# A change to a kernel

A Trainium2 kernel in raw Bass. Each change is traced through the code before it is run; then its result is given, and at the end why.

## The inputs

The reference program's inputs, by name, type and shape:

~~~text
x: float32 [8, 256, 128]
ctx_768: float32 [8, 256, 96]
L0_xattn_Wq: float32 [128, 128]
L0_xattn_Wk: float32 [128, 96]
L0_xattn_Wv: float32 [128, 96]
L0_xattn_Wo: float32 [128, 128]
L0_ffn_gate_w: float32 [128, 8]
L0_ffn_gate_b: float32 [8]
L0_ffn_sw1: float32 [1, 128, 256]
L0_ffn_sb1: float32 [1, 256]
L0_ffn_sw2: float32 [1, 128, 128]
L0_ffn_sb2: float32 [1, 128]
L0_ffn_rw1: float32 [8, 128, 256]
L0_ffn_rb1: float32 [8, 256]
L0_ffn_rw2: float32 [8, 128, 128]
L0_ffn_rb2: float32 [8, 128]
~~~

## The kernel

This version passes the check below.

~~~python
from contextlib import ExitStack
import concourse.bass as bass
from concourse import mybir
F32 = mybir.dt.float32
F32R = mybir.dt.float32r
ALU = mybir.AluOpType
ACT = mybir.ActivationFunctionType
X = mybir.AxisListType.X
P = 128
EPS = 1e-5
def xattn_moe_kernel(nc, x, ctx, wq, wk, wv, wo, gate_w, gate_b, sw1, sb1, sw2, sb2, rw1, rb1, rw2, rb2, out):
    B, S, D = x.shape
    DC = ctx.shape[2]
    E = rw1.shape[0]
    NX = E + 1
    FF = rw2.shape[1]
    IB = S // P
    CB = 2
    TC = CB * IB
    N = TC * P
    C = B // CB
    assert D == P and FF == P and N == 512 and NX % 3 == 0
    with ExitStack() as stack:
        def sb(name, shape, dt=F32):
            return stack.enter_context(nc.sbuf_tensor(name, shape, dt))
        def sem(name):
            return stack.enter_context(nc.semaphore(name))
        bank = [stack.enter_context(nc.psum_tensor(f"bank{i}", [P, 512], F32)) for i in range(8)]
        x_sb = sb("x_sb", [P, B * IB, D])
        ctx_sb = sb("ctx_sb", [P, B * IB, DC])
        wq_sb, wk_sb, wv_sb, wo_sb = sb("wq_sb", [P, D]), sb("wk_sb", [P, DC]), sb("wv_sb", [P, DC]), sb("wo_sb", [P, D])
        w1_sb = sb("w1_sb", [P, NX, 2 * FF])
        w2_sb = sb("w2_sb", [P, NX, D])
        b1_rows = sb("b1_rows", [NX, 2 * FF])
        b2_rows = sb("b2_rows", [P, D])
        sb2_col = sb("sb2_col", [P, 1])
        gate_w_sb = sb("gate_w_sb", [P, P])
        gate_b_col = sb("gate_b_col", [P, 1])
        ident = sb("ident", [P, P])
        mean_of_partitions = sb("mean_of_partitions", [P, P])
        minus_half = sb("minus_half", [P, 8])
        descending = sb("descending", [P, E])
        pick_f = sb("pick_f", [P, E, P])
        pick = sb("pick", [P, E, P], F32R)
        wo_t = sb("wo_t", [P, D])
        qk_w = sb("qk_w", [P, DC])
        vo_w = sb("vo_w", [DC, D])
        b1_cols = sb("b1_cols", [P, 2, NX])
        w1_head, w1_rest = sb("w1_head", [P, NX, 2 * FF], F32R), sb("w1_rest", [P, NX, 2 * FF], F32R)
        w2_head, w2_rest = sb("w2_head", [P, NX, D], F32R), sb("w2_rest", [P, NX, D], F32R)
        b2_head, b2_rest = sb("b2_head", [P, D], F32R), sb("b2_rest", [P, D], F32R)
        gate_head, gate_rest = sb("gate_head", [P, P], F32R), sb("gate_rest", [P, P], F32R)
        ln_stats = sb("ln_stats", [P, 2, TC, 6])
        ln_mv = sb("ln_mv", [P, 2, TC, 2])
        ln_veps = sb("ln_veps", [P, 2, TC])
        ln_rstd = sb("ln_rstd", [P, 2, TC])
        xn = sb("xn", [P, 2, TC, D])
        xn_t = sb("xn_t", [P, N])
        ctx_t = sb("ctx_t", [DC, N])
        t_sb = sb("t_sb", [DC, N])
        v_sb = sb("v_sb", [P, C, TC, D])
        sim_sq = sb("sim_sq", [P, CB])
        row_max = sb("row_max", [P, CB, IB])
        sim_stats = sb("sim_stats", [P, CB, 6])
        sim_mv = sb("sim_mv", [P, CB, 2])
        sim_avg = sb("sim_avg", [P, CB, 2])
        sim_veps = sb("sim_veps", [P, CB])
        sim_r = sb("sim_r", [P, CB])
        neg_max = sb("neg_max", [P, CB, IB])
        prob = sb("prob", [P, CB, IB, S])
        row_sum = sb("row_sum", [P, CB, IB])
        row_inv = sb("row_inv", [P, CB, IB])
        prob_t = sb("prob_t", [P, CB, IB, S])
        x1 = sb("x1", [P, B * IB, D])
        logits_t = sb("logits_t", [E, N])
        logits = sb("logits", [P, TC, E])
        g_sum, g_inv = sb("g_sum", [P, TC]), sb("g_inv", [P, TC])
        g_z, g_exp, g_p = sb("g_z", [P, TC, E]), sb("g_exp", [P, TC, E]), sb("g_p", [P, TC, E])
        g_best = [sb(f"g_best{k}", [P, TC]) for k in range(2)]
        g_first = [sb(f"g_first{k}", [P, TC]) for k in range(2)]
        g_eq = [sb(f"g_eq{k}", [P, TC, E]) for k in range(2)]
        g_rank = [sb(f"g_rank{k}", [P, TC, E]) for k in range(2)]
        g_hot = [sb(f"g_hot{k}", [P, TC, E]) for k in range(2)]
        g_left, g_mask, g_cw = sb("g_left", [P, TC, E]), sb("g_mask", [P, TC, E]), sb("g_cw", [P, TC, E])
        cw_parts = sb("cw_parts", [P, TC, 2, E])
        x2_head = sb("x2_head", [P, C, N], F32R)
        x2_rest = sb("x2_rest", [P, C, N], F32R)
        cw_t = sb("cw_t", [P, C, N], F32R)
        silu = sb("silu", [P, 3, N])
        act = sb("act", [P, 3, N])
        act_head = sb("act_head", [P, 3, N], F32R)
        act_rest = sb("act_rest", [P, 3, N], F32R)
        out_t = sb("out_t", [P, N])
        x_in = [sem(f"x_in{c}") for c in range(C)]
        ctx_in = [sem(f"ctx_in{c}") for c in range(C)]
        attn_w_in, ffn_w_in, small_in, stored = sem("attn_w_in"), sem("ffn_w_in"), sem("small_in"), sem("stored")
        ident_ready, consts_ready, pool_order = sem("ident_ready"), sem("consts_ready"), sem("pool_order")
        w_heads, w_rests = sem("w_heads"), sem("w_rests")
        setup_ps, setup_sb = sem("setup_ps"), sem("setup_sb")
        dve_order = sem("dve_order")
        ln_var, ln_r, xn_ready = [sem("ln1_var"), sem("ln2_var")], [sem("ln1_r"), sem("ln2_r")], [sem("xn1_ready"), sem("xn2_ready")]
        xnt_ps, xnt_sb, ctxt_ps, ctxt_sb = sem("xnt_ps"), sem("xnt_sb"), sem("ctxt_ps"), sem("ctxt_sb")
        t_ps, t_ready, v_ps, v_ready = sem("t_ps"), sem("t_ready"), sem("v_ps"), sem("v_ready")
        sim_ps, simstat_sb, simavg_ps, simavg_sb = sem("sim_ps"), sem("simstat_sb"), sem("simavg_ps"), sem("simavg_sb")
        simvar_sb, simr_sb, negmax_sb = sem("simvar_sb"), sem("simr_sb"), sem("negmax_sb")
        prob_sb, probt_ps, probt_sb, attn_ps, x1_ready = sem("prob_sb"), sem("probt_ps"), sem("probt_sb"), sem("attn_ps"), sem("x1_ready")
        x2t_ps, x2_head_sb, x2_rest_sb = sem("x2t_ps"), sem("x2_head_sb"), sem("x2_rest_sb")
        lgt_ps, lgt_sb, lg_ps, lg_sb = sem("lgt_ps"), sem("lgt_sb"), sem("lg_ps"), sem("lg_sb")
        mask_sb = sem("mask_sb")
        gz_sb, gexp_sb, cw_sb, cwt_ps, cwt_sb = sem("gz_sb"), sem("gexp_sb"), sem("cw_sb"), sem("cwt_ps"), sem("cwt_sb")
        a_ps, b_ps, cw_ps, silu_sb, scaled_sb = sem("a_ps"), sem("b_ps"), sem("cw_ps"), sem("silu_sb"), sem("scaled_sb")
        act_sb, head_sb, rest_sb, y_ps = sem("act_sb"), sem("head_sb"), sem("rest_sb"), sem("y_ps")
        out_ps, outt_sb, tok_ps, final_sb = sem("out_ps"), sem("outt_sb"), sem("tok_ps"), sem("final_sb")
        x_dram = x.rearrange("b (p i) d -> p b i d", i=IB)
        ctx_dram = ctx.rearrange("b (p i) d -> p b i d", i=IB)
        out_dram = out.rearrange("(c b) (p i) d -> c p b (i d)", i=IB, b=CB)
        def tiles(c):
            return slice(TC * c, TC * (c + 1))
        def per_token(v, shape):
            return v.unsqueeze(2).broadcast_to(shape)
        HID, CW_B, OUT_B, PROB, LATE = bank[0:3], bank[3], bank[4], bank[5:7], bank[7]
        def early(c):
            return bank[3:5] if c == 1 else PROB
        GROUPS = [(0, 1), (1, 3), (3, 6), (6, NX)]
        ORDER_OF_SPLITS = 2
        def splits_for(e):
            return ORDER_OF_SPLITS + 2 * (1 + next(g for g, (lo, hi) in enumerate(GROUPS) if lo <= e < hi))
        def split_list():
            yield gate_head[:, :], gate_rest[:, :], gate_w_sb[:, :]
            yield b2_head[:, :], b2_rest[:, :], b2_rows[:, :]
            for lo, hi in GROUPS:
                yield w1_head[:, lo:hi, :], w1_rest[:, lo:hi, :], w1_sb[:, lo:hi, :]
                yield w2_head[:, lo:hi, :], w2_rest[:, lo:hi, :], w2_sb[:, lo:hi, :]
        PE_AT = {"transpose_inputs": (-6, 4), "project": (-5, 4), "scores": (-4, 4), "scores_average": (-1, 3),
                 "transpose_prob": (1, 4), "attend": (2, 4), "transpose_x2": (5, 3), "router": (6, 3),
                 "transpose_logits": (7, 3), "transpose_cw": (10, 3)}
        ACT_AT = {"input_copies": (-5, 0), "projection_copies": (-4, 0), "exponentials": (0, 2), "prob_copies": (2, 0),
                  "x2_heads": (5, 2), "logits_bias": (6, 2), "logits_copy": (7, 2), "router_exp": (9, 2), "cw_copy": (10, 2)}
        DVE_AT = {"first_statistics": (-9, 2), "first_normalise": (-8, 2), "statistics_0": (-3, 2), "statistics_1": (-2, 2),
                  "variance": (-1, 0), "scale": (-1, 2), "residual": (3, 2), "second_normalise": (4, 2), "x2_rests": (5, 2),
                  "router_logits": (7, 2), "router_select": (8, 2), "router_weights": (9, 2)}
        POOL_AT = {"first_rstd": (-8, 0), "scores_rstd": (-1, 0), "second_rstd": (4, 0)}
        def due(table, n, place):
            return [(piece, c) for piece, (slot, where) in table.items() for c in range(C)
                    if where == place and (c - 1) * NX + slot == n]
        block = stack.enter_context(nc.Block())
        @block.sync
        def _(sp):
            def load_x(c):
                sp.dma_start(x_sb[:, tiles(c), :].rearrange("p (b i) d -> p b i d", i=IB),
                             x_dram[:, CB * c:CB * (c + 1)]).then_inc(x_in[c], 16)
            def load_ctx(c):
                sp.dma_start(ctx_sb[:, tiles(c), :].rearrange("p (b i) d -> p b i d", i=IB),
                             ctx_dram[:, CB * c:CB * (c + 1)]).then_inc(ctx_in[c], 16)
            load_x(0)
            for dst, src in ((wq_sb, wq), (wk_sb, wk), (wo_sb, wo), (wv_sb, wv)):
                sp.dma_start(dst[:, :], src).then_inc(attn_w_in, 16)
            load_ctx(0)
            load_x(1)
            load_ctx(1)
            sp.dma_start(b1_rows[0:1, :], sb1).then_inc(small_in, 16)
            sp.dma_start(b1_rows[1:NX, :], rb1).then_inc(small_in, 16)
            sp.dma_start(sb2_col[:, :], sb2.rearrange("a d -> d a")).then_inc(small_in, 16)
            sp.dma_start(gate_b_col[0:E, :], gate_b.rearrange("(e a) -> e a", a=1)).then_inc(small_in, 16)
            sp.wait_ge(consts_ready, 1)
            sp.dma_start(b2_rows[0:E, :], rb2).then_inc(small_in, 16)
            sp.dma_start(b2_rows[E:2 * E, :], rb2).then_inc(small_in, 16)
            sp.dma_start(gate_w_sb[:, 0:E], gate_w).then_inc(small_in, 16)
            sp.dma_start(w1_sb[:, 0, :], sw1[0]).then_inc(ffn_w_in, 16)
            sp.dma_start(w2_sb[:, 0, :], sw2[0]).then_inc(ffn_w_in, 16)
            sp.dma_start(w1_sb[:, 1:NX, :], rw1.rearrange("e d f -> d e f")).then_inc(ffn_w_in, 16)
            sp.dma_start(w2_sb[:, 1:NX, :], rw2.rearrange("e f d -> f e d")).then_inc(ffn_w_in, 16)
            for c in range(2, C):
                load_x(c)
                load_ctx(c)
            for c in range(C):
                sp.wait_ge(final_sb, c + 1)
                sp.dma_start(out_dram[c], x1[:, tiles(c), :].rearrange("p (b i) d -> p b (i d)", i=IB)).then_inc(stored, 16)
            sp.wait_ge(stored, 16 * C)
        @block.gpsimd
        def _(pool):
            order = [0]
            def wait_own(ins):
                order[0] += 1
                ins.then_inc(pool_order, 1)
                pool.wait_ge(pool_order, order[0])
            def rstd(which, c):
                pool.wait_ge(ln_var[which], c + 1)
                if c >= 1:
                    pool.wait_ge(xn_ready[which], c)
                pool.tensor_tensor(ln_rstd[:, which, :], ln_veps[:, which, :], minus_half[:, 0:TC], ALU.pow).then_inc(ln_r[which], 1)
            def scores_rstd(c):
                pool.wait_ge(simvar_sb, c + 1)
                if c >= 1:
                    pool.wait_ge(prob_sb, CB * c)
                pool.tensor_tensor(sim_r[:, :], sim_veps[:, :], minus_half[:, 0:CB], ALU.pow).then_inc(simr_sb, 1)
            def split_rests(lo, hi):
                for k, (head, rest, whole) in enumerate(split_list()):
                    if lo <= k < hi:
                        pool.wait_ge(w_heads, k + 1)
                        pool.tensor_tensor(rest, whole, head.bitcast(F32), ALU.subtract).then_inc(w_rests, 1)
            def expert_rest(c, e):
                n, k = NX * c + e, e % 3
                pool.wait_ge(head_sb, n + 1)
                if n >= 3:
                    pool.wait_ge(y_ps, n - 2)
                pool.tensor_tensor(act_rest[:, k, :], act[:, k, :], act_head[:, k, :].bitcast(F32), ALU.subtract).then_inc(rest_sb, 1)
            wait_own(pool.memset(minus_half[:, :], -0.5))
            wait_own(pool.memset(ident[:, :], 0.0))
            pool.affine_select(out=ident[:, :], in_=ident[:, :], compare_op=ALU.not_equal, fill=1.0, base=0,
                               pattern=[[-1, P]], channel_multiplier=1).then_inc(ident_ready, 1)
            wait_own(pool.memset(gate_w_sb[:, :], 0.0))
            wait_own(pool.memset(b2_rows[:, :], 0.0))
            pool.memset(mean_of_partitions[:, :], 1.0 / P).then_inc(consts_ready, 1)
            rstd(0, 0)
            for k in range(E):
                pool.memset(descending[:, k:k + 1], float(E - k)).then_inc(consts_ready, 1)
            rstd(0, 1)
            pool.memset(cw_t[:, :, :].bitcast(F32), 0.0).then_inc(consts_ready, 1)
            wait_own(pool.memset(pick_f[:, :, :], 0.0))
            for base in (0, -E):
                wait_own(pool.affine_select(out=pick_f[:, :, :], in_=pick_f[:, :, :], compare_op=ALU.not_equal, fill=1.0,
                                            base=base, pattern=[[-1, E], [0, P]], channel_multiplier=1))
            scores_rstd(0)
            split_rests(0, 2)
            rstd(1, 0)
            split_rests(2, 6)
            scores_rstd(1)
            pool.tensor_copy(pick[:, :, :], pick_f[:, :, :]).then_inc(consts_ready, 1)
            pieces = {"first_rstd": lambda c: rstd(0, c), "second_rstd": lambda c: rstd(1, c), "scores_rstd": scores_rstd}
            for n in range(NX * C):
                for piece, c in due(POOL_AT, n, 0):
                    pieces[piece](c)
                if n in (0, 2):
                    split_rests(6 + n, 8 + n)
                expert_rest(n // NX, n % NX)
                for piece, c in due(POOL_AT, n, 1):
                    pieces[piece](c)
        @block.scalar
        def _(scalar):
            copy = scalar.copy
            def xn_copy(c):
                scalar.wait_ge(xnt_ps, c + 1)
                if c >= 1:
                    scalar.wait_ge(t_ps, c)
                copy(xn_t[:, :], early(c)[0][:, :]).then_inc(xnt_sb, 1)
            def ctx_copy(c):
                scalar.wait_ge(ctxt_ps, c + 1)
                if c >= 1:
                    scalar.wait_ge(sim_ps, CB * c)
                copy(ctx_t[:, :], early(c)[1][0:DC, :]).then_inc(ctxt_sb, 1)
            def t_copy(c):
                scalar.wait_ge(t_ps, c + 1)
                if c >= 1:
                    scalar.wait_ge(sim_ps, CB * c)
                copy(t_sb[:, :], early(c)[0][0:DC, :]).then_inc(t_ready, 1)
            def v_copy(c):
                scalar.wait_ge(v_ps, c + 1)
                copy(v_sb[:, c].rearrange("p t d -> p (t d)"), early(c)[1][:, :]).then_inc(v_ready, 1)
            def exponentials(c):
                scalar.wait_ge(negmax_sb, c + 1)
                if c >= 1:
                    scalar.wait_ge(probt_ps, CB * c)
                    scalar.wait_ge(x1_ready, c)
                for j in range(CB):
                    for i in range(IB):
                        last = scalar.activation(prob[:, j, i, :], early(c)[j][:, i * S:(i + 1) * S], ACT.Exp,
                                                 bias=neg_max[:, j, i:i + 1], scale=sim_r[:, j:j + 1],
                                                 accum_out=row_sum[:, j, i:i + 1])
                    last.then_inc(prob_sb, 1)
            def prob_copy(m):
                j = m % CB
                scalar.wait_ge(probt_ps, m + 1)
                if m >= CB:
                    scalar.wait_ge(attn_ps, m // CB)
                copy(prob_t[:, j].rearrange("p k q -> p (k q)"), PROB[j][:, :]).then_inc(probt_sb, 1)
            def x2_heads(c):
                scalar.wait_ge(x2t_ps, c + 1)
                copy(x2_head[:, c, :], LATE[:, :]).then_inc(x2_head_sb, 1)
            def logits_bias(c):
                scalar.wait_ge(lgt_ps, c + 1)
                if c >= 1:
                    scalar.wait_ge(lg_ps, c)
                scalar.activation(logits_t[:, :], LATE[0:E, :], ACT.Identity, bias=gate_b_col[0:E, :]).then_inc(lgt_sb, 1)
            def logits_copy(c):
                scalar.wait_ge(lg_ps, c + 1)
                if c >= 1:
                    scalar.wait_ge(gz_sb, c)
                copy(logits[:, :, :].rearrange("p t e -> p (t e)"), LATE[:, 0:TC * E]).then_inc(lg_sb, 1)
            def router_exp(c):
                scalar.wait_ge(gz_sb, c + 1)
                if c >= 1:
                    scalar.wait_ge(cw_sb, c)
                scalar.activation(g_exp[:, :, :], g_z[:, :, :], ACT.Exp).then_inc(gexp_sb, 1)
            def cw_copy(c):
                scalar.wait_ge(cwt_ps, c + 1)
                if c == 0:
                    scalar.wait_ge(consts_ready, 2 + E)
                copy(cw_t[0:2 * E, c, :], LATE[0:2 * E, :]).then_inc(cwt_sb, 1)
            def split_heads(lo, hi):
                for k, (head, _, whole) in enumerate(split_list()):
                    if lo <= k < hi:
                        copy(head, whole).then_inc(w_heads, 1)
            def expert_silu(c, e):
                n, k = NX * c + e, e % 3
                scalar.wait_ge(a_ps, n + 1)
                if n >= 3:
                    scalar.wait_ge(act_sb, n - 2)
                scalar.activation(silu[:, k, :], HID[(2 * n) % 3][:, :], ACT.Silu, bias=b1_cols[:, 0, e:e + 1]).then_inc(silu_sb, 1)
            def expert_head(n):
                k = n % 3
                scalar.wait_ge(act_sb, n + 1)
                if n >= 3:
                    scalar.wait_ge(y_ps, n - 2)
                copy(act_head[:, k, :], act[:, k, :]).then_inc(head_sb, 1)
            def out_bias(c):
                scalar.wait_ge(y_ps, NX * (c + 1))
                if c >= 1:
                    scalar.wait_ge(tok_ps, c)
                scalar.activation(out_t[:, :], OUT_B[:, :], ACT.Identity, bias=sb2_col[:, :]).then_inc(outt_sb, 1)
            scalar.wait_ge(setup_ps, 1)
            copy(wo_t[:, :], bank[0][:, 0:D]).then_inc(setup_sb, 1)
            scalar.wait_ge(setup_ps, 2)
            copy(qk_w[:, :], bank[1][:, 0:DC]).then_inc(setup_sb, 1)
            scalar.wait_ge(setup_ps, 3)
            copy(vo_w[:, :], bank[2][0:DC, 0:D]).then_inc(setup_sb, 1)
            ctx_copy(0)
            xn_copy(0)
            v_copy(0)
            t_copy(0)
            scalar.wait_ge(small_in, 16 * 7)
            scalar.wait_ge(setup_ps, 4)
            copy(b1_cols[:, :, :].rearrange("p h e -> p (h e)"), bank[0][:, 0:2 * NX]).then_inc(setup_sb, 1)
            xn_copy(1)
            ctx_copy(1)
            split_heads(0, 2)
            exponentials(0)
            prob_copy(0)
            prob_copy(1)
            t_copy(1)
            v_copy(1)
            scalar.wait_ge(ffn_w_in, 64)
            split_heads(2, 6)
            x2_heads(0)
            split_heads(6, 10)
            logits_bias(0)
            logits_copy(0)
            def input_copies(c):
                xn_copy(c)
                ctx_copy(c)
            def projection_copies(c):
                t_copy(c)
                v_copy(c)
            def prob_copies(c):
                for j in range(CB):
                    prob_copy(CB * c + j)
            pieces = {"input_copies": input_copies, "projection_copies": projection_copies, "exponentials": exponentials,
                      "prob_copies": prob_copies, "x2_heads": x2_heads, "logits_bias": logits_bias,
                      "logits_copy": logits_copy, "router_exp": router_exp, "cw_copy": cw_copy}
            for n in range(NX * C):
                c, e = n // NX, n % NX
                if e == 2 and c >= 1:
                    out_bias(c - 1)
                for piece, k in due(ACT_AT, n, 0):
                    pieces[piece](k)
                expert_silu(c, e)
                for piece, k in due(ACT_AT, n, 1):
                    pieces[piece](k)
                if n >= 1:
                    expert_head(n - 1)
                for piece, k in due(ACT_AT, n, 2):
                    pieces[piece](k)
            expert_head(NX * C - 1)
            out_bias(C - 1)
        @block.vector
        def _(dve):
            order = [0]
            def own(ins):
                order[0] += 1
                return ins.then_inc(dve_order, 1)
            def wait_own():
                dve.wait_ge(dve_order, order[0])
            def ln_statistics(which, c, src):
                for i in range(TC):
                    own(dve.bn_stats(ln_stats[:, which, i, :], src[:, TC * c + i, :]))
                wait_own()
                for i in range(TC):
                    own(dve.bn_aggr(ln_mv[:, which, i, :], ln_stats[:, which, i, :]))
                wait_own()
                if c >= 1:
                    dve.wait_ge(ln_r[which], c)
                dve.tensor_scalar(ln_veps[:, which, :], ln_mv[:, which, :, 1], EPS, None, ALU.add).then_inc(ln_var[which], 1)
            def ln_normalise(which, c, src, transposed):
                dve.wait_ge(ln_r[which], c + 1)
                if c >= 1:
                    dve.wait_ge(transposed, c)
                for i in range(TC):
                    last = dve.tensor_scalar(xn[:, which, i, :], src[:, TC * c + i, :], ln_mv[:, which, i, 0:1],
                                             ln_rstd[:, which, i:i + 1], ALU.subtract, ALU.mult)
                last.then_inc(xn_ready[which], 1)
            def scores_statistics(m):
                j = m % CB
                scores = early(m // CB)[j]
                dve.wait_ge(sim_ps, m + 1)
                own(dve.tensor_reduce(row_max[:, j, :], scores[:, :].rearrange("p (i k) -> p i k", i=IB), X, ALU.max))
                own(dve.bn_stats(sim_stats[:, j, :], scores[:, :]))
                wait_own()
                own(dve.bn_aggr(sim_mv[:, j, :], sim_stats[:, j, :]))
            def scores_squares(c):
                wait_own()
                own(dve.tensor_tensor(sim_sq[:, :], sim_mv[:, :, 0], sim_mv[:, :, 0], ALU.mult))
                wait_own()
                dve.tensor_tensor(sim_mv[:, :, 1], sim_sq[:, :], sim_mv[:, :, 1], ALU.add).then_inc(simstat_sb, 1)
            def scores_variance(c):
                dve.wait_ge(simavg_ps, c + 1)
                dve.tensor_copy(sim_avg[:, :, :].rearrange("p j k -> p (j k)"), LATE[:, 0:2 * CB]).then_inc(simavg_sb, 1)
                dve.wait_ge(simavg_sb, c + 1)
                own(dve.tensor_tensor(sim_sq[:, :], sim_avg[:, :, 0], sim_avg[:, :, 0], ALU.mult))
                wait_own()
                dve.scalar_tensor_tensor(sim_veps[:, :], sim_avg[:, :, 1], EPS, sim_sq[:, :],
                                         ALU.add, ALU.subtract).then_inc(simvar_sb, 1)
            def scores_scale(c):
                dve.wait_ge(simr_sb, c + 1)
                if c >= 1:
                    dve.wait_ge(prob_sb, CB * c)
                for j in range(CB):
                    last = dve.tensor_scalar(neg_max[:, j, :], row_max[:, j, :], sim_r[:, j:j + 1], -1.0, ALU.mult, ALU.mult)
                last.then_inc(negmax_sb, 1)
            def residual(c):
                dve.wait_ge(prob_sb, CB * (c + 1))
                own(dve.reciprocal(row_inv[:, :, :], row_sum[:, :, :]))
                wait_own()
                dve.wait_ge(attn_ps, c + 1)
                for i in range(TC):
                    last = dve.scalar_tensor_tensor(x1[:, TC * c + i, :], LATE[:, i * D:(i + 1) * D],
                                                    row_inv[:, i // IB, i % IB:i % IB + 1], x_sb[:, TC * c + i, :],
                                                    ALU.mult, ALU.add)
                last.then_inc(x1_ready, 1)
            def second_statistics(c):
                dve.wait_ge(x1_ready, c + 1)
                ln_statistics(1, c, x1)
            def x2_rests(c):
                dve.wait_ge(x2_head_sb, c + 1)
                dve.tensor_tensor(x2_rest[:, c, :], LATE[:, :], x2_head[:, c, :].bitcast(F32), ALU.subtract).then_inc(x2_rest_sb, 1)
            full = [P, TC, E]
            def router_logits(c):
                dve.wait_ge(lg_sb, c + 1)
                own(dve.tensor_reduce(g_best[0][:, :], logits[:, :, :], X, ALU.max))
                wait_own()
                if c >= 1:
                    dve.wait_ge(gexp_sb, c)
                dve.tensor_tensor(g_z[:, :, :], logits[:, :, :], per_token(g_best[0][:, :], full), ALU.subtract).then_inc(gz_sb, 1)
            def router_select(c):
                for k, left in enumerate((logits, g_left)):
                    if k == 1:
                        own(dve.scalar_tensor_tensor(g_left[:, :, :], g_hot[0][:, :, :], -3.0e38, logits[:, :, :], ALU.mult, ALU.add))
                        wait_own()
                        own(dve.tensor_reduce(g_best[1][:, :], g_left[:, :, :], X, ALU.max))
                        wait_own()
                    own(dve.tensor_tensor(g_eq[k][:, :, :], left[:, :, :], per_token(g_best[k][:, :], full), ALU.is_ge))
                    wait_own()
                    own(dve.tensor_tensor(g_rank[k][:, :, :], g_eq[k][:, :, :],
                                          descending[:, :].unsqueeze(1).broadcast_to(full), ALU.mult))
                    wait_own()
                    own(dve.tensor_reduce(g_first[k][:, :], g_rank[k][:, :, :], X, ALU.max))
                    wait_own()
                    own(dve.tensor_tensor(g_hot[k][:, :, :], g_rank[k][:, :, :], per_token(g_first[k][:, :], full), ALU.is_equal))
                    wait_own()
                dve.tensor_tensor(g_mask[:, :, :], g_hot[0][:, :, :], g_hot[1][:, :, :], ALU.add).then_inc(mask_sb, 1)
            def router_weights(c):
                dve.wait_ge(gexp_sb, c + 1)
                dve.wait_ge(mask_sb, c + 1)
                own(dve.tensor_reduce(g_sum[:, :], g_exp[:, :, :], X, ALU.add))
                own(dve.tensor_tensor(g_p[:, :, :], g_exp[:, :, :], g_mask[:, :, :], ALU.mult))
                wait_own()
                own(dve.reciprocal(g_inv[:, :], g_sum[:, :]))
                wait_own()
                if c >= 1:
                    dve.wait_ge(cwt_ps, c)
                own(dve.tensor_tensor(cw_parts[:, :, 0, :].bitcast(F32R), g_p[:, :, :], per_token(g_inv[:, :], full), ALU.mult))
                own(dve.tensor_tensor(g_cw[:, :, :], g_p[:, :, :], per_token(g_inv[:, :], full), ALU.mult))
                wait_own()
                dve.tensor_tensor(cw_parts[:, :, 1, :], g_cw[:, :, :], cw_parts[:, :, 0, :], ALU.subtract).then_inc(cw_sb, 1)
            def expert_gate(c, e, between):
                n, k = NX * c + e, e % 3
                dve.wait_ge(silu_sb, n + 1)
                if e >= 1:
                    dve.wait_ge(cw_ps, E * c + e)
                    dve.tensor_tensor(silu[:, k, :], silu[:, k, :], CW_B[:, :], ALU.mult).then_inc(scaled_sb, 1)
                between()
                if e >= 1:
                    dve.wait_ge(scaled_sb, E * c + e)
                dve.wait_ge(b_ps, n + 1)
                if n >= 3:
                    dve.wait_ge(rest_sb, n - 2)
                dve.scalar_tensor_tensor(act[:, k, :], HID[(2 * n + 1) % 3][:, :], b1_cols[:, 1, e:e + 1], silu[:, k, :],
                                         ALU.add, ALU.mult).then_inc(act_sb, 1)
            def final(c):
                dve.wait_ge(tok_ps, c + 1)
                rows = x1[:, tiles(c), :].rearrange("p t d -> p (t d)")
                dve.tensor_tensor(rows, CW_B[:, :], rows, ALU.add).then_inc(final_sb, 1)
            for c in range(2):
                dve.wait_ge(x_in[c], 16)
                ln_statistics(0, c, x_sb)
                ln_normalise(0, c, x_sb, xnt_ps)
            scores_statistics(0)
            scores_statistics(1)
            scores_squares(0)
            scores_variance(0)
            scores_scale(0)
            dve.wait_ge(consts_ready, 1 + E)
            residual(0)
            second_statistics(0)
            ln_normalise(1, 0, x1, x2t_ps)
            scores_statistics(CB)
            x2_rests(0)
            scores_statistics(CB + 1)
            scores_squares(1)
            scores_variance(1)
            scores_scale(1)
            router_logits(0)
            router_select(0)
            dve.wait_ge(setup_sb, 4)
            def first_statistics(c):
                dve.wait_ge(x_in[c], 16)
                ln_statistics(0, c, x_sb)
            def attention_output(c):
                residual(c)
                second_statistics(c)
            def statistics_1(c):
                scores_statistics(CB * c + 1)
                scores_squares(c)
            pieces = {"first_statistics": first_statistics, "first_normalise": lambda c: ln_normalise(0, c, x_sb, xnt_ps),
                      "statistics_0": lambda c: scores_statistics(CB * c), "statistics_1": statistics_1,
                      "variance": scores_variance, "scale": scores_scale, "residual": attention_output,
                      "second_normalise": lambda c: ln_normalise(1, c, x1, x2t_ps), "x2_rests": x2_rests,
                      "router_logits": router_logits, "router_select": router_select, "router_weights": router_weights}
            def run(n, place):
                for piece, c in due(DVE_AT, n, place):
                    pieces[piece](c)
            for n in range(NX * C):
                c, e = n // NX, n % NX
                if e == 3 and c >= 1:
                    final(c - 1)
                run(n, 0)
                expert_gate(c, e, lambda: run(n, 1))
                run(n, 2)
            final(C - 1)
        @block.tensor
        def _(pe):
            def mm(dst, lhs, rhs, start=True, stop=True):
                return pe.matmul(dst, lhs, rhs, start=start, stop=stop, skip_group_check=True)
            def transpose_x(c):
                pe.wait_ge(xn_ready[0], c + 1)
                if c >= 2:
                    pe.wait_ge(probt_sb, CB * c - 1)
                for i in range(TC):
                    last = pe.transpose(early(c)[0][:, i * P:(i + 1) * P], xn[:, 0, i, :], ident[:, :])
                last.then_inc(xnt_ps, 1)
            def transpose_ctx(c):
                pe.wait_ge(ctx_in[c], 16)
                if c >= 2:
                    pe.wait_ge(probt_sb, CB * c)
                for i in range(TC):
                    last = pe.transpose(early(c)[1][0:DC, i * P:(i + 1) * P], ctx_sb[:, TC * c + i, :], ident[:, :])
                last.then_inc(ctxt_ps, 1)
            def project_q(c):
                pe.wait_ge(xnt_sb, c + 1)
                mm(early(c)[0][0:DC, :], qk_w[:, :], xn_t[:, :]).then_inc(t_ps, 1)
            def project_v(c):
                pe.wait_ge(ctxt_sb, c + 1)
                for i in range(TC):
                    last = mm(early(c)[1][:, i * D:(i + 1) * D], ctx_t[:, i * P:(i + 1) * P], vo_w[:, :])
                last.then_inc(v_ps, 1)
            def scores(c):
                pe.wait_ge(t_ready, c + 1)
                pe.wait_ge(ctxt_sb, c + 1)
                pe.wait_ge(v_ready, c + 1)
                for j in range(CB):
                    for i in range(IB):
                        q = (IB * j + i) * P
                        last = mm(early(c)[j][:, i * S:(i + 1) * S], t_sb[:, q:q + P], ctx_t[:, j * S:(j + 1) * S])
                    last.then_inc(sim_ps, 1)
            def scores_average(c):
                pe.wait_ge(simstat_sb, c + 1)
                if c == 0:
                    pe.wait_ge(consts_ready, 1)
                else:
                    pe.wait_ge(lg_sb, c)
                mm(LATE[:, 0:2 * CB], mean_of_partitions[:, :], sim_mv[:, :, :].rearrange("p j k -> p (j k)")).then_inc(simavg_ps, 1)
            def transpose_prob(c):
                pe.wait_ge(prob_sb, CB * (c + 1))
                for j in range(CB):
                    for k in range(IB):
                        for i in range(IB):
                            last = pe.transpose(PROB[j][:, k * S + i * P:k * S + (i + 1) * P],
                                                prob[:, j, i, k * P:(k + 1) * P], ident[:, :])
                    last.then_inc(probt_ps, 1)
            def attend(c):
                pe.wait_ge(v_ready, c + 1)
                if c >= 1:
                    pe.wait_ge(cwt_sb, c)
                for j in range(CB):
                    pe.wait_ge(probt_sb, CB * c + j + 1)
                    for i in range(IB):
                        for k in range(IB):
                            last = mm(LATE[:, (IB * j + i) * D:(IB * j + i + 1) * D], prob_t[:, j, k, i * P:(i + 1) * P],
                                      v_sb[:, c, IB * j + k, :], start=k == 0, stop=k == IB - 1)
                last.then_inc(attn_ps, 1)
            def transpose_x2(c):
                pe.wait_ge(xn_ready[1], c + 1)
                pe.wait_ge(x1_ready, c + 1)
                for i in range(TC):
                    last = pe.transpose(LATE[:, i * P:(i + 1) * P], xn[:, 1, i, :], ident[:, :])
                last.then_inc(x2t_ps, 1)
            def router(c):
                pe.wait_ge(x2_head_sb, c + 1)
                pe.wait_ge(x2_rest_sb, c + 1)
                if c == 0:
                    pe.wait_ge(w_rests, 1)
                parts = [(g, xs) for g in (gate_head, gate_rest) for xs in (x2_head, x2_rest)]
                for k, (g, xs) in enumerate(parts):
                    last = mm(LATE[:, :], g[:, :], xs[:, c, :], start=k == 0, stop=k == 3)
                last.then_inc(lgt_ps, 1)
            def transpose_logits(c):
                pe.wait_ge(lgt_sb, c + 1)
                for i in range(TC):
                    last = pe.transpose(LATE[:, i * E:(i + 1) * E], logits_t[:, i * P:(i + 1) * P], ident[0:E, 0:E])
                last.then_inc(lg_ps, 1)
            def transpose_cw(c):
                pe.wait_ge(cw_sb, c + 1)
                pe.wait_ge(lg_sb, c + 1)
                if c + 1 < C:
                    pe.wait_ge(simavg_sb, c + 2)
                for i in range(TC):
                    last = pe.transpose(LATE[0:2 * E, i * P:(i + 1) * P], cw_parts[:, i].rearrange("p h e -> p (h e)"), ident[:, :])
                last.then_inc(cwt_ps, 1)
            def hidden(c, e, half):
                n = NX * c + e
                dst = HID[(2 * n + half) % 3]
                cols = slice(half * FF, (half + 1) * FF)
                if half == 0 and n >= 2:
                    pe.wait_ge(act_sb, n - 1)
                if half == 1 and n >= 1:
                    pe.wait_ge(silu_sb, n)
                mm(dst[:, :], w1_head[:, e, cols], x2_head[:, c, :], True, False)
                mm(dst[:, :], w1_head[:, e, cols], x2_rest[:, c, :], False, False)
                mm(dst[:, :], w1_rest[:, e, cols], x2_head[:, c, :], False, True).then_inc((a_ps, b_ps)[half], 1)
            def spread_cw(c, e):
                if E * c + e == 1:
                    pe.wait_ge(prob_sb, 2 * CB)
                else:
                    pe.wait_ge(scaled_sb, E * c + e - 1)
                if e == 1:
                    pe.wait_ge(cwt_sb, c + 1)
                    if c == 0:
                        pe.wait_ge(consts_ready, 3 + E)
                if e == 3 and c >= 1:
                    pe.wait_ge(final_sb, c)
                mm(CW_B[:, :], pick[:, e - 1, :], cw_t[:, c, :]).then_inc(cw_ps, 1)
            def down(n):
                c, e, k = n // NX, n % NX, n % 3
                pe.wait_ge(head_sb, n + 1)
                pe.wait_ge(rest_sb, n + 1)
                if e == 0 and c >= 1:
                    pe.wait_ge(outt_sb, c)
                if e == 1:
                    if c == 0:
                        pe.wait_ge(w_rests, 2)
                    mm(OUT_B[:, :], b2_head[:, :], cw_t[:, c, :], False, False)
                    mm(OUT_B[:, :], b2_rest[:, :], cw_t[:, c, :], False, False)
                mm(OUT_B[:, :], w2_head[:, e, :], act_head[:, k, :], e == 0, False)
                mm(OUT_B[:, :], w2_head[:, e, :], act_rest[:, k, :], False, False)
                mm(OUT_B[:, :], w2_rest[:, e, :], act_head[:, k, :], False, e == NX - 1).then_inc(y_ps, 1)
            def to_tokens(c, cw_used):
                pe.wait_ge(outt_sb, c + 1)
                pe.wait_ge(scaled_sb, cw_used)
                for i in range(TC):
                    last = pe.transpose(CW_B[:, i * P:(i + 1) * P], out_t[:, i * P:(i + 1) * P], ident[:, :])
                last.then_inc(tok_ps, 1)
            pe.wait_ge(ident_ready, 1)
            pe.wait_ge(attn_w_in, 64)
            pe.transpose(bank[0][:, 0:D], wo_sb[:, :], ident[:, :]).then_inc(setup_ps, 1)
            mm(bank[1][:, 0:DC], wq_sb[:, :], wk_sb[:, :]).then_inc(setup_ps, 1)
            pe.wait_ge(setup_sb, 1)
            mm(bank[2][0:DC, 0:D], wv_sb[:, :], wo_t[:, :]).then_inc(setup_ps, 1)
            transpose_ctx(0)
            transpose_x(0)
            pe.wait_ge(setup_sb, 3)
            project_v(0)
            project_q(0)
            scores(0)
            transpose_x(1)
            transpose_ctx(1)
            pe.wait_ge(small_in, 16 * 7)
            for h in range(2):
                last = pe.transpose(bank[0][:, h * NX:(h + 1) * NX], b1_rows[:, h * FF:(h + 1) * FF], ident[0:NX, 0:NX])
            last.then_inc(setup_ps, 1)
            scores_average(0)
            project_q(1)
            project_v(1)
            transpose_prob(0)
            attend(0)
            scores(1)
            transpose_x2(0)
            router(0)
            transpose_logits(0)
            scores_average(1)
            pe.wait_ge(setup_sb, 4)
            def transpose_inputs(c):
                transpose_x(c)
                transpose_ctx(c)
            def project(c):
                project_q(c)
                project_v(c)
            pieces = {"transpose_inputs": transpose_inputs, "project": project, "scores": scores,
                      "scores_average": scores_average, "transpose_prob": transpose_prob, "attend": attend,
                      "transpose_x2": transpose_x2, "router": router, "transpose_logits": transpose_logits,
                      "transpose_cw": transpose_cw}
            def run(n, place):
                for piece, c in due(PE_AT, n, place):
                    pieces[piece](c)
            for n in range(NX * C):
                c, e = n // NX, n % NX
                if c == 0:
                    pe.wait_ge(w_rests, splits_for(e))
                run(n, 0)
                hidden(c, e, 0)
                if e == 3 and c >= 1:
                    to_tokens(c - 1, E * c + e - 1)
                run(n, 1)
                hidden(c, e, 1)
                run(n, 2)
                if e not in (0, 1, 3):
                    spread_cw(c, e)
                run(n, 3)
                if n >= 2:
                    down(n - 2)
                if e in (1, 3):
                    spread_cw(c, e)
                run(n, 4)
            down(NX * C - 2)
            down(NX * C - 1)
            to_tokens(C - 1, E * C)
_INS = ['x', 'ctx_768', 'L0_xattn_Wq', 'L0_xattn_Wk', 'L0_xattn_Wv', 'L0_xattn_Wo', 'L0_ffn_gate_w', 'L0_ffn_gate_b',
        'L0_ffn_sw1', 'L0_ffn_sb1', 'L0_ffn_sw2', 'L0_ffn_sb2', 'L0_ffn_rw1', 'L0_ffn_rb1', 'L0_ffn_rw2', 'L0_ffn_rb2']
_OUTS = [((8, 256, 128), 'float32')]
def kernel(**inputs):
    import numpy as _np
    import concourse.bacc as _bacc
    from concourse import mybir as _mybir
    from concourse.bass_utils import run_bass_kernel_spmd as _run
    nc = _bacc.Bacc("TRN2", target_bir_lowering=False, num_devices=1)
    arrays, args = {}, []
    for name in _INS:
        a = _np.ascontiguousarray(inputs[name])
        arrays[f"in_{name}_dram"] = a
        args.append(nc.dram_tensor(f"in_{name}_dram", a.shape, _mybir.dt.from_np(a.dtype), kind="ExternalInput").ap())
    for i, (shape, dtype) in enumerate(_OUTS):
        dt = _mybir.dt.from_np(_np.dtype(dtype))
        args.append(nc.dram_tensor(f"out_{i}_dram", shape, dt, kind="ExternalOutput").ap())
    xattn_moe_kernel(nc, *args)
    r = _run(nc, [arrays], core_ids=[0])
    got = tuple(r.results[0][f"out_{i}_dram"] for i in range(len(_OUTS)))
    return got[0]
~~~

## The check

Each version is built for the chip and then run in the instruction-level simulator with its race detector on. The run must end, and the outputs must be finite and agree with the reference within bounds. A version can fail by a data race, a semaphore race, a deadlock, NaN or inf, wrong values, a read of memory that it has not written, or a refusal by the build. The simulator fills memory that was never written with NaN and refuses most reads of bytes that still belong to an earlier tile.

## Change 1, to the kernel above

~~~diff
--- before.py
+++ after.py
@@ -34,8 +34,8 @@
         b1_rows = sb("b1_rows", [NX, 2 * FF])
         b2_rows = sb("b2_rows", [P, D])
         sb2_col = sb("sb2_col", [P, 1])
-        gate_w_sb = sb("gate_w_sb", [P, P])
-        gate_b_col = sb("gate_b_col", [P, 1])
+        gate_w_sb = sb("gate_w_sb", [P, E])
+        gate_b_sb = sb("gate_b_sb", [P, E])
         ident = sb("ident", [P, P])
         mean_of_partitions = sb("mean_of_partitions", [P, P])
         minus_half = sb("minus_half", [P, 8])
@@ -49,7 +49,7 @@
         w1_head, w1_rest = sb("w1_head", [P, NX, 2 * FF], F32R), sb("w1_rest", [P, NX, 2 * FF], F32R)
         w2_head, w2_rest = sb("w2_head", [P, NX, D], F32R), sb("w2_rest", [P, NX, D], F32R)
         b2_head, b2_rest = sb("b2_head", [P, D], F32R), sb("b2_rest", [P, D], F32R)
-        gate_head, gate_rest = sb("gate_head", [P, P], F32R), sb("gate_rest", [P, P], F32R)
+        gate_parts = sb("gate_parts", [P, 2, E], F32R)
         ln_stats = sb("ln_stats", [P, 2, TC, 6])
         ln_mv = sb("ln_mv", [P, 2, TC, 2])
         ln_veps = sb("ln_veps", [P, 2, TC])
@@ -72,7 +72,7 @@
         row_inv = sb("row_inv", [P, CB, IB])
         prob_t = sb("prob_t", [P, CB, IB, S])
         x1 = sb("x1", [P, B * IB, D])
-        logits_t = sb("logits_t", [E, N])
+        logits_part = sb("logits_part", [P, TC, E])
         logits = sb("logits", [P, TC, E])
         g_sum, g_inv = sb("g_sum", [P, TC]), sb("g_inv", [P, TC])
         g_z, g_exp, g_p = sb("g_z", [P, TC, E]), sb("g_exp", [P, TC, E]), sb("g_p", [P, TC, E])
@@ -105,7 +105,7 @@
         simvar_sb, simr_sb, negmax_sb = sem("simvar_sb"), sem("simr_sb"), sem("negmax_sb")
         prob_sb, probt_ps, probt_sb, attn_ps, x1_ready = sem("prob_sb"), sem("probt_ps"), sem("probt_sb"), sem("attn_ps"), sem("x1_ready")
         x2t_ps, x2_head_sb, x2_rest_sb = sem("x2t_ps"), sem("x2_head_sb"), sem("x2_rest_sb")
-        lgt_ps, lgt_sb, lg_ps, lg_sb = sem("lgt_ps"), sem("lgt_sb"), sem("lg_ps"), sem("lg_sb")
+        lg_ps, lg_sb = sem("lg_ps"), sem("lg_sb")
         mask_sb = sem("mask_sb")
         gz_sb, gexp_sb, cw_sb, cwt_ps, cwt_sb = sem("gz_sb"), sem("gexp_sb"), sem("cw_sb"), sem("cwt_ps"), sem("cwt_sb")
         a_ps, b_ps, cw_ps, silu_sb, scaled_sb = sem("a_ps"), sem("b_ps"), sem("cw_ps"), sem("silu_sb"), sem("scaled_sb")
@@ -126,19 +126,19 @@
         def splits_for(e):
             return ORDER_OF_SPLITS + 2 * (1 + next(g for g, (lo, hi) in enumerate(GROUPS) if lo <= e < hi))
         def split_list():
-            yield gate_head[:, :], gate_rest[:, :], gate_w_sb[:, :]
+            yield gate_parts[:, 0, :], gate_parts[:, 1, :], gate_w_sb[:, :]
             yield b2_head[:, :], b2_rest[:, :], b2_rows[:, :]
             for lo, hi in GROUPS:
                 yield w1_head[:, lo:hi, :], w1_rest[:, lo:hi, :], w1_sb[:, lo:hi, :]
                 yield w2_head[:, lo:hi, :], w2_rest[:, lo:hi, :], w2_sb[:, lo:hi, :]
         PE_AT = {"transpose_inputs": (-6, 4), "project": (-5, 4), "scores": (-4, 4), "scores_average": (-1, 3),
                  "transpose_prob": (1, 4), "attend": (2, 4), "transpose_x2": (5, 3), "router": (6, 3),
-                 "transpose_logits": (7, 3), "transpose_cw": (10, 3)}
+                 "transpose_cw": (10, 3)}
         ACT_AT = {"input_copies": (-5, 0), "projection_copies": (-4, 0), "exponentials": (0, 2), "prob_copies": (2, 0),
-                  "x2_heads": (5, 2), "logits_bias": (6, 2), "logits_copy": (7, 2), "router_exp": (9, 2), "cw_copy": (10, 2)}
+                  "x2_heads": (5, 2), "router_exp": (9, 2), "cw_copy": (10, 2)}
         DVE_AT = {"first_statistics": (-9, 2), "first_normalise": (-8, 2), "statistics_0": (-3, 2), "statistics_1": (-2, 2),
                   "variance": (-1, 0), "scale": (-1, 2), "residual": (3, 2), "second_normalise": (4, 2), "x2_rests": (5, 2),
-                  "router_logits": (7, 2), "router_select": (8, 2), "router_weights": (9, 2)}
+                  "router_logits": (6, 2), "router_select": (8, 2), "router_weights": (9, 2)}
         POOL_AT = {"first_rstd": (-8, 0), "scores_rstd": (-1, 0), "second_rstd": (4, 0)}
         def due(table, n, place):
             return [(piece, c) for piece, (slot, where) in table.items() for c in range(C)
@@ -161,11 +161,11 @@
             sp.dma_start(b1_rows[0:1, :], sb1).then_inc(small_in, 16)
             sp.dma_start(b1_rows[1:NX, :], rb1).then_inc(small_in, 16)
             sp.dma_start(sb2_col[:, :], sb2.rearrange("a d -> d a")).then_inc(small_in, 16)
-            sp.dma_start(gate_b_col[0:E, :], gate_b.rearrange("(e a) -> e a", a=1)).then_inc(small_in, 16)
+            sp.dma_start(gate_b_sb[:, :], gate_b.partition_broadcast(P)).then_inc(small_in, 16)
             sp.wait_ge(consts_ready, 1)
             sp.dma_start(b2_rows[0:E, :], rb2).then_inc(small_in, 16)
             sp.dma_start(b2_rows[E:2 * E, :], rb2).then_inc(small_in, 16)
-            sp.dma_start(gate_w_sb[:, 0:E], gate_w).then_inc(small_in, 16)
+            sp.dma_start(gate_w_sb[:, :], gate_w).then_inc(small_in, 16)
             sp.dma_start(w1_sb[:, 0, :], sw1[0]).then_inc(ffn_w_in, 16)
             sp.dma_start(w2_sb[:, 0, :], sw2[0]).then_inc(ffn_w_in, 16)
             sp.dma_start(w1_sb[:, 1:NX, :], rw1.rearrange("e d f -> d e f")).then_inc(ffn_w_in, 16)
@@ -209,7 +209,6 @@
             wait_own(pool.memset(ident[:, :], 0.0))
             pool.affine_select(out=ident[:, :], in_=ident[:, :], compare_op=ALU.not_equal, fill=1.0, base=0,
                                pattern=[[-1, P]], channel_multiplier=1).then_inc(ident_ready, 1)
-            wait_own(pool.memset(gate_w_sb[:, :], 0.0))
             wait_own(pool.memset(b2_rows[:, :], 0.0))
             pool.memset(mean_of_partitions[:, :], 1.0 / P).then_inc(consts_ready, 1)
             rstd(0, 0)
@@ -277,16 +276,6 @@
             def x2_heads(c):
                 scalar.wait_ge(x2t_ps, c + 1)
                 copy(x2_head[:, c, :], LATE[:, :]).then_inc(x2_head_sb, 1)
-            def logits_bias(c):
-                scalar.wait_ge(lgt_ps, c + 1)
-                if c >= 1:
-                    scalar.wait_ge(lg_ps, c)
-                scalar.activation(logits_t[:, :], LATE[0:E, :], ACT.Identity, bias=gate_b_col[0:E, :]).then_inc(lgt_sb, 1)
-            def logits_copy(c):
-                scalar.wait_ge(lg_ps, c + 1)
-                if c >= 1:
-                    scalar.wait_ge(gz_sb, c)
-                copy(logits[:, :, :].rearrange("p t e -> p (t e)"), LATE[:, 0:TC * E]).then_inc(lg_sb, 1)
             def router_exp(c):
                 scalar.wait_ge(gz_sb, c + 1)
                 if c >= 1:
@@ -343,8 +332,6 @@
             split_heads(2, 6)
             x2_heads(0)
             split_heads(6, 10)
-            logits_bias(0)
-            logits_copy(0)
             def input_copies(c):
                 xn_copy(c)
                 ctx_copy(c)
@@ -355,8 +342,8 @@
                 for j in range(CB):
                     prob_copy(CB * c + j)
             pieces = {"input_copies": input_copies, "projection_copies": projection_copies, "exponentials": exponentials,
-                      "prob_copies": prob_copies, "x2_heads": x2_heads, "logits_bias": logits_bias,
-                      "logits_copy": logits_copy, "router_exp": router_exp, "cw_copy": cw_copy}
+                      "prob_copies": prob_copies, "x2_heads": x2_heads,
+                      "router_exp": router_exp, "cw_copy": cw_copy}
             for n in range(NX * C):
                 c, e = n // NX, n % NX
                 if e == 2 and c >= 1:
@@ -444,6 +431,13 @@
                 dve.tensor_tensor(x2_rest[:, c, :], LATE[:, :], x2_head[:, c, :].bitcast(F32), ALU.subtract).then_inc(x2_rest_sb, 1)
             full = [P, TC, E]
             def router_logits(c):
+                sums = LATE[:, 0:TC * 2 * E].rearrange("p (t h e) -> p t h e", t=TC, h=2)
+                if c == 0:
+                    dve.wait_ge(small_in, 16 * 7)
+                dve.wait_ge(lg_ps, c + 1)
+                own(dve.tensor_tensor(logits_part[:, :, :], sums[:, :, 0, :], gate_b_sb[:, :].unsqueeze(1).broadcast_to(full), ALU.add))
+                wait_own()
+                dve.tensor_tensor(logits[:, :, :], sums[:, :, 1, :], logits_part[:, :, :], ALU.add).then_inc(lg_sb, 1)
                 dve.wait_ge(lg_sb, c + 1)
                 own(dve.tensor_reduce(g_best[0][:, :], logits[:, :, :], X, ALU.max))
                 wait_own()
@@ -508,17 +502,17 @@
             scores_squares(0)
             scores_variance(0)
             scores_scale(0)
-            dve.wait_ge(consts_ready, 1 + E)
             residual(0)
             second_statistics(0)
             ln_normalise(1, 0, x1, x2t_ps)
             scores_statistics(CB)
             x2_rests(0)
+            dve.wait_ge(consts_ready, 1 + E)
+            router_logits(0)
             scores_statistics(CB + 1)
             scores_squares(1)
             scores_variance(1)
             scores_scale(1)
-            router_logits(0)
             router_select(0)
             dve.wait_ge(setup_sb, 4)
             def first_statistics(c):
@@ -618,14 +612,10 @@
                 pe.wait_ge(x2_rest_sb, c + 1)
                 if c == 0:
                     pe.wait_ge(w_rests, 1)
-                parts = [(g, xs) for g in (gate_head, gate_rest) for xs in (x2_head, x2_rest)]
-                for k, (g, xs) in enumerate(parts):
-                    last = mm(LATE[:, :], g[:, :], xs[:, c, :], start=k == 0, stop=k == 3)
-                last.then_inc(lgt_ps, 1)
-            def transpose_logits(c):
-                pe.wait_ge(lgt_sb, c + 1)
-                for i in range(TC):
-                    last = pe.transpose(LATE[:, i * E:(i + 1) * E], logits_t[:, i * P:(i + 1) * P], ident[0:E, 0:E])
+                for i in range(TC):
+                    for k, xs in enumerate((x2_head, x2_rest)):
+                        last = mm(LATE[:, i * 2 * E:(i + 1) * 2 * E], xs[:, c, i * P:(i + 1) * P],
+                                  gate_parts[:, :, :].rearrange("p h e -> p (h e)"), start=k == 0, stop=k == 1)
                 last.then_inc(lg_ps, 1)
             def transpose_cw(c):
                 pe.wait_ge(cw_sb, c + 1)
@@ -704,7 +694,6 @@
             scores(1)
             transpose_x2(0)
             router(0)
-            transpose_logits(0)
             scores_average(1)
             pe.wait_ge(setup_sb, 4)
             def transpose_inputs(c):
@@ -715,8 +704,7 @@
                 project_v(c)
             pieces = {"transpose_inputs": transpose_inputs, "project": project, "scores": scores,
                       "scores_average": scores_average, "transpose_prob": transpose_prob, "attend": attend,
-                      "transpose_x2": transpose_x2, "router": router, "transpose_logits": transpose_logits,
-                      "transpose_cw": transpose_cw}
+                      "transpose_x2": transpose_x2, "router": router, "transpose_cw": transpose_cw}
             def run(n, place):
                 for piece, c in due(PE_AT, n, place):
                     pieces[piece](c)
~~~

### Trace

1. The hunks in order, with E=8, NX=9, B=8, C=4, TC=4, IB=2, N=512 for the given shapes.
 - `gate_w_sb` shrinks to [P,8]; `gate_b_col` becomes `gate_b_sb` [P,8].
 - `gate_head`/`gate_rest` become `gate_parts` [P,2,8] F32R.
 - `logits_t` goes; `logits_part` [P,4,8] arrives.
 - Semaphores `lgt_ps`, `lgt_sb` go; `lg_ps`, `lg_sb` stay.
 - `split_list` entry 0 now names the halves of `gate_parts`.
 - The tables lose `transpose_logits`, `logits_bias`, `logits_copy`; `router_logits` moves from slot 7 to slot 6.
 - SP: `gate_b` is loaded broadcast over partitions, and `gate_w` fills the whole tile.
 - Pool: the memset of `gate_w_sb` goes.
 - ACT: the two logits functions, their setup calls and their entries in `pieces` go.
 - DVE: `router_logits` gets two PSUM-reading adds and increments `lg_sb`; in the setup it moves before `scores_statistics(3)`, and the `consts_ready` wait moves later.
 - PE: `router` does eight small matmuls into `LATE[:, 0:64]` (bank 7); `transpose_logits` goes.

2. Loads. Increments of `small_in` are two for `b1_rows`, one each for `sb2_col` and `gate_b_sb`, two for `b2_rows`, one for `gate_w_sb`: 7 × 16 = 112, the value waited for by ACT, PE and now DVE. As 112 is the total, the wait can be met only when all have landed. `gate_b.partition_broadcast(P)` gives a [128,8] source with repeated reads; the Trainium skill's DMA page allows a source to repeat, and the destination names each element once.

3. Is any byte of `gate_w_sb` unwritten without the memset? `gate_w` is [128,8] and the destination is `gate_w_sb[:, :]`, also [128,8]. All is written. ACT reads it in `split_heads(0, 2)` after `scalar.wait_ge(small_in, 16 * 7)`. The remaining `consts_ready` wait on SP still follows the own-waited memset of `b2_rows`, so those DMAs stay ordered.

4. `gate_parts`. ACT writes [:,0,:] as F32R and increments `w_heads`. Pool waits `w_heads, 1`, subtracts `head.bitcast(F32)` from `gate_w_sb`, writes [:,1,:] as F32R, and increments `w_rests`. PE waits `w_rests, 1` at c=0, which covers both halves through Pool. All operands are SBUF, legal for Pool. Both matmul operands, `x2_head`/`x2_rest` and `gate_parts`, were written through F32R outputs.

5. Matmul geometry. `lhs = xs[:, c, i*P:(i+1)*P]` is [128 features, 128 tokens]; `rhs` is [128,16], contiguous. The product `lhs.T @ rhs` is [128 tokens, 16]. Destinations are columns 0–15, 16–31, 32–47, 48–63 of one 2 KiB bank. Token tile i matches `xn[:, 1, i, :]`, which `transpose_x2` put at columns i*P. The placing of tokens, by partition and tile, is the one the old transposes gave.

6. Does `start=True` of tile i=1 damage tile 0? By the PSUM page of the Trainium skill, the flag clears bits over the whole bank but not data. Tile 0 has had both k=0 and k=1 matmuls before tile 1 starts, and matmuls complete in program order. Tile 1's k=1 then adds on columns whose bits k=0 just set. After i=3 nothing accumulates on older columns. Clean.

7. Values. Columns h=0 hold (x_head+x_rest)·g_head, and h=1 hold (x_head+x_rest)·g_rest: the same four products as before. The first add gives h=0 plus bias, the second adds h=1. `sums` splits 64 columns as t=4, h=2, e=8, matching i*2E + h*E + e. The bias varies along e, and `gate_b_sb[:, :].unsqueeze(1).broadcast_to(full)` does so. Only rounding order differs.

8. Legality of the adds. Each has one PSUM tensor (`sums`) and one SBUF tensor (`gate_b_sb`, `logits_part`). The limit of one PSUM tensor input for VectorE is met, and all start at partition 0, so neither is the pair of SBUF inputs that can hang. The output is fp32 SBUF.

9. Same-engine ordering in DVE. The first add is `own` followed by `wait_own()`, so the second reads finished `logits_part`. The second increments `lg_sb`, and `dve.wait_ge(lg_sb, c + 1)` precedes the reduce. `lg_sb` now has only this incrementer, once per chunk; `lg_ps` only `router`. Counts 1..4 match.

10. Overwrite of `logits` for c≥1. Chunk 1's adds come at n=6. Readers for chunk 0 are the reduce and `router_select(0)`, all `own` with waits, and the `g_z` subtraction, which increments `gz_sb` only. Is that subtraction finished? `router_weights(0)` at n=0 waited `gexp_sb, 1`, and ACT's `router_exp(0)` waited `gz_sb, 1`. Closed. `g_z` itself is still guarded by `gexp_sb, c`. For c=3 the adds are at n=24 and `router_weights(2)` was at n=18: same chain. `logits_part` was last read by the second add, covered by `lg_sb`.

11. Bank 7 before `router`. `router(c)` waits `x2_head_sb` and `x2_rest_sb`, so both readers of the transposed x2 are done. DVE then waits `lg_ps, c + 1`, on the last matmul, so PE writing and DVE reading do not overlap.

12. Bank 7 after `router`. In setup `scores_average(1)` waits `lg_sb, 1`; that add is after the completed first add, so both reads of `LATE` are finished. In the loop, chunk 1's `router` is at n=6 and `scores_average(2)` at n=8 waits `lg_sb, 2`. For chunk 3 there is no later average; `transpose_cw(3)` at n=28 waits `lg_sb, 4`. No ACT reader of the logits remains.

13. Setup deadlock? DVE runs `scores_statistics(2)`, `x2_rests(0)`, then `router_logits(0)`. `scores(1)` precedes `transpose_x2(0)` on PE, so `sim_ps` 3 arrives. `router(0)` needs `x2_head_sb` (ACT, after `ffn_w_in` and `split_heads(2, 6)`), `x2_rest_sb`, and `w_rests` 1, which Pool gives before `rstd(1, 0)`. None needs a later DVE step. PE then waits `simstat_sb, 2`, which DVE supplies after `router_logits(0)`. Pool's `scores_rstd(1)` waits behind `split_rests(2, 6)`, whose heads ACT copied before `x2_heads(0)`. No cycle.

14. Loop deadlock? At n=6 DVE place 2 runs `statistics_0(2)` and then `router_logits(1)`. PE reaches `router(1)` at place 3 after hidden halves needing `act_sb` 5 and `silu_sb` 6, and `spread_cw(0, 6)` needing `scaled_sb` 5. All are met by DVE work at or before n=5 and ACT silu(5). `x2_head_sb`/`x2_rest_sb` came at n=5. `down(4)` follows `router(1)` on PE and is not needed by the wait. `statistics_0(2)` needs `scores(2)` from n=5. At n=24 `router(3)` runs alike.

15. The moved `consts_ready, 1 + E` wait: the only DVE reader of those constants is `descending` in `router_select`, still later. Does anything depend on ACT's removed waits? `exponentials(1)` has `probt_ps` and `x1_ready`; `x2_heads` writes a separate chunk slice; `cw_copy(0)` waits `cwt_ps` and `consts_ready`. PE's dropped `lgt_sb` guarded only `logits_t` and the bank, handled in steps 11 and 12. PE's first `CW_B` write still waits `prob_sb, 4`.

16. Weighing. No stale name remains in the printed lines: `lgt_*`, `logits_t` and `gate_b_col` have no surviving use. Memory use falls. The riskiest new access is the pair of DVE reads of bank 7 against the next PE write, closed by `pe.wait_ge(lg_sb, c)` in `scores_average` and `pe.wait_ge(lg_sb, c + 1)` in `transpose_cw`. The small remaining doubt is builder acceptance of the F32R matmul with 16 moving columns, on which the Trainium skill states no bar. The forecast is a pass.

Verdict before the run: it passes the check (chance of passing: 90 in 100).

### Result

The version passed the check.

## Why change 1 passed

A near version deadlocked:

~~~text
DeadlockException: Deadlock detected!
simulate(): machine quiescent with 13 timeline(s) still parked — deadlock:
  Core 0: PE waits for DVE, DVE waits for PE.
  Core 0: PE is stuck at I-1436 (Matmult, kernel.py:546): lg_sb (Sem150) is 0 and must be >= 1. DVE I-752 (TensorTensor, kernel.py:440) would add 1, but comes 8 instructions after I-739, where DVE is stuck; 3 more instructions would add to it.
  Core 0: DVE is stuck at I-739 (TensorCopy, kernel.py:403): simavg_ps (Sem136) is 1 and must be >= 2. PE I-1436 (Matmult, kernel.py:546) would add 1, but PE is stuck at it; 2 more instructions would add to it.
[cut]
~~~

From that version to this one:

~~~diff
--- before.py
+++ after.py
@@ -503,5 +503,4 @@
             scores_variance(0)
             scores_scale(0)
-            dve.wait_ge(consts_ready, 1 + E)
             residual(0)
             second_statistics(0)
@@ -509,9 +508,10 @@
             scores_statistics(CB)
             x2_rests(0)
+            dve.wait_ge(consts_ready, 1 + E)
+            router_logits(0)
             scores_statistics(CB + 1)
             scores_squares(1)
             scores_variance(1)
             scores_scale(1)
-            router_logits(0)
             router_select(0)
             dve.wait_ge(setup_sb, 4)
~~~

This change makes DVE the only incrementer of `lg_sb`. In the starting kernel ACT's `logits_copy` raised it, so DVE could run `scores_variance(1)` before `router_logits(0)`. PE still runs `router(0)` and then `scores_average(1)`, whose matmul waits on `pe.wait_ge(lg_sb, c)` with c = 1. The order on DVE therefore decides the case. Here `router_logits(0)` stands right after `x2_rests(0)`, ahead of `scores_variance(1)`. It needs only `lg_ps` 1, `small_in` 112 and its own earlier work, so `lg_sb` reaches 1, PE issues the average, and `simavg_ps` reaches 2.

The near version has `router_logits(0)` after `scores_scale(1)`. DVE parks at I-739, the `tensor_copy` in `scores_variance`, with `simavg_ps` at 1 and 2 needed. The increment must come from I-1436, where PE is parked with `lg_sb` at 0. The one that would raise `lg_sb`, I-752, stands later on the stuck DVE queue. The cycle is closed, on every schedule.

The rule comes from the code and the message: an in-order queue cannot reach the increment that its own current wait depends on. Moving `dve.wait_ge(consts_ready, 1 + E)` plays no part in the cycle. In the loop, `router_logits` at slot 6 precedes `variance` at slot 8 of the same nine.

The trace in hindsight. The forecast was right. Step 13 decided it: it follows DVE through `x2_rests(0)` into `router_logits(0)`, finds that nothing there needs a later DVE step, and has PE's `simstat_sb, 2` supplied afterwards. Step 12 names the `lg_sb, 1` wait of `scores_average(1)`, the other half of the cycle in the near version. The pass settles step 16's doubt about the build accepting the F32R matmul with 16 moving columns. Behaviour on a chip was not run.

To carry over. When a semaphore's increment moves from one engine to another, list what the new engine waits for ahead of it in its queue, and check that none of those waits depends on what the engine that waits for this increment issues at or after that wait, in the setup code as well as in the loop.
